# A change to a kernel

A Trainium2 kernel in raw Bass. Each change is traced through the code before it is run; then its result is given, and at the end why.

## The inputs

From the reference program:

~~~python
kernel_name = 'mk_conv_seq_d2_conv_nchw256_r2_c8f706'
~~~

The reference program's inputs, by name, type and shape:

~~~text
x: float32 [4, 128, 32, 32]
L0_conv_tm1_w: float32 [4, 128, 3, 3]
L0_conv_tm1_b: float32 [4]
L0_conv_tr1_w: float32 [2, 128, 3, 3]
L0_conv_tr1_b: float32 [2]
L0_conv_dcn1_w: float32 [128, 128, 3, 3]
L0_conv_bn1_g: float32 [128]
L0_conv_bn1_b: float32 [128]
L0_conv_tm2_w: float32 [4, 128, 3, 3]
L0_conv_tm2_b: float32 [4]
L0_conv_tr2_w: float32 [2, 128, 3, 3]
L0_conv_tr2_b: float32 [2]
L0_conv_dcn2_w: float32 [128, 128, 3, 3]
L0_conv_bn2_g: float32 [128]
L0_conv_bn2_b: float32 [128]
L1_conv_wq: float32 [16, 128]
L1_conv_bq: float32 [16]
L1_conv_wk: float32 [16, 128]
L1_conv_bk: float32 [16]
L1_conv_wv: float32 [128, 128]
L1_conv_bv: float32 [128]
L1_conv_gamma: float32 []
~~~

## The kernel

This version passes the check below. Parts that the changes do not touch are left out, as marked.

~~~python
import concourse.bass as bass
from concourse import mybir
from contextlib import ExitStack
def deform_resblock_attention(nc, x, tm_w, tm_b, tr_w, tr_b, dcn_w, bn_g, bn_b,
                              wq, bq, wk, bk, wv, bv, gamma, out, tables):
    f32, i32, bf16 = mybir.dt.float32, mybir.dt.int32, mybir.dt.bfloat16
    ALU, ACT, AX = mybir.AluOpType, mybir.ActivationFunctionType, mybir.AxisListType
    N, C, H, W = x.shape
    HW = H * W
    PIX = N * HW
    P = 128
    assert N * W == P and C == P
    KH = 3
    TAPS = KH * KH
    NOFF = 6
    BANK = 512
    TS = HW // P
    TROWS = P // W
    GTILES = BANK // P
    IGROUPS = TS // GTILES
    GROUPS = N * IGROUPS
    GT = TAPS * GTILES
    ITILES = IGROUPS * GT
    TILES = GROUPS * GT
    DENSE_FROM = TAPS // 2
    DENSE = [2] * GROUPS
    MOST = max(DENSE)
    GATHER = [[k for k in range(TAPS) if not DENSE_FROM <= k < DENSE_FROM + d] for d in DENSE]
    STEPS = [len(taps) for taps in GATHER]
    FIRST = [sum(STEPS[:g]) for g in range(GROUPS + 1)]
    BLOCKS = [(g, s) for g in range(GROUPS) for s in range(STEPS[g])]
    NB = len(BLOCKS)
# ... lines 33 to 38 stand in the diff
    ST_RING = 6
    SEL_RING = 3
    PARTS = 3
    HK = PARTS * W
    ROUND = 12582912.0
    REACH = P - W
    BN_EPS = 1e-5
    D = wq.shape[0]
    LAYERS = 2
    BV = LAYERS * NOFF
    GAM = BV + C
    ROWLEN = GAM + 1
# ... lines 51 to 54 left out
    with ExitStack() as ctx:
        def sb(name, shape, dt=f32):
            return ctx.enter_context(nc.sbuf_tensor(name, shape, dt))
        def sem(name):
            return ctx.enter_context(nc.semaphore(name))
        X = sb("X", [P, PIX])
        A = [sb(f"A{l}", [P, PIX]) for l in range(LAYERS)]
        XN = [X, A[1]]
        XT = sb("XT", [P, PIX // P, C])
        ZS = sb("ZS", [P, KH, TS, KH * NOFF])
        US = sb("US", [P, TS, KH, NOFF])
        OFT = sb("OFT", [P, N, TS, NOFF])
        band = sb("band", [P, KH, 2 * REACH + P])
        ident = band[:, 1, REACH:REACH + P]
        identb = sb("identb", [P, P], bf16)
        zeros = sb("zeros", [P, 4 * C])
        ones = sb("ones", [1, P])
        grid_i = sb("grid_i", [P, 2], i32)
        gridw = sb("gridw", [P, 1])
# ... lines 74 to 87 stand in the diff
        grid_w = sb("grid_w", [P, W])
        HP = sb("HP", [P, 2, MOST * GTILES, 2, PARTS, W], bf16)
        HS = sb("HS", [HK, 2, MOST, 2, BANK], bf16)
        SEL = sb("SEL", [P, QT + 1, P], bf16)
        ST = sb("ST", [P, ST_RING, BANK])
        CTD = sb("CTD", [P, BANK])
        V = sb("V", [P, V_RING, GTILES, C])
        U = sb("U", [P, V_RING, GTILES, C])
# ... lines 96 to 99 left out
        rowb = sb("rowb", [P, ROWLEN])
        bn = [sb(f"bn{l}", [P, 2]) for l in range(LAYERS)]
        stats = sb("stats", [P, GROUPS, 6])
        mv = sb("mv", [P, 2])
        nrm = sb("nrm", [P, 8])
# ... lines 105 to 114 stand in the diff
        qk_T = sb("qk_T", [P, 2, STACK])
        wv_T = sb("wv_T", [P, C])
        cols_row = sb("cols_row", [1, 6, STACK])
# ... lines 118 to 142 left out
        bank = [ctx.enter_context(nc.psum_tensor(f"bank{i}", [P, BANK], f32))[:] for i in range(2)]
        pair = [ctx.enter_context(nc.psum_tensor(f"pair{i}", [P, 2 * BANK], f32)) for i in range(3)]
# ... lines 145 to 150 left out
        conv_acc = pair[0][:, 0:BANK]
        dense_acc = pair[0][:, BANK:2 * BANK]
        hat_acc = pair[1][:, 0:BANK]
        job_acc = pair[1][:, BANK:2 * BANK]
# ... lines 155 to 160 stand in the diff
        small_in = sem("small_in")
        consts = sem("consts")
# ... lines 163 to 166 left out
        setup_cp = sem("setup_cp")
# ... lines 168 to 172 left out
        u_pe = sem("u_pe")
        u_act = sem("u_act")
        off_pe = sem("off_pe")
        off_ready = sem("off_ready")
        dve_step = sem("dve_step")
        rows_ready = sem("rows_ready")
        wgt_ready = sem("wgt_ready")
        table_out = [[sem(f"table_out{l}_{n}") for n in range(N)] for l in range(LAYERS)]
# ... lines 181 to 186 stand in the diff
        acc_cp = [sem(f"acc_cp{l}") for l in range(LAYERS)]
        acc_stats = [sem(f"acc_stats{l}") for l in range(LAYERS)]
        var_ready = sem("var_ready")
        root_ready = sem("root_ready")
        norm_ready = sem("norm_ready")
        xn_ready = sem("xn_ready")
# ... lines 193 to 215 left out
        hats_full = [sem(f"hats_full{l}") for l in range(LAYERS)]
        hats_rest = [sem(f"hats_rest{l}") for l in range(LAYERS)]
        hats_high = [sem(f"hats_high{l}") for l in range(LAYERS)]
        hats_mid = [sem(f"hats_mid{l}") for l in range(LAYERS)]
        hats_ready = [sem(f"hats_ready{l}") for l in range(LAYERS)]
        hats_turned = [sem(f"hats_turned{l}") for l in range(LAYERS)]
        hs_ready = [sem(f"hs_ready{l}") for l in range(LAYERS)]
        hx_mm = [sem(f"hx_mm{l}") for l in range(LAYERS)]
        hx_ready = [sem(f"hx_ready{l}") for l in range(LAYERS)]
        hy_mm = [sem(f"hy_mm{l}") for l in range(LAYERS)]
        st_ready = [sem(f"st_ready{l}") for l in range(LAYERS)]
# ... lines 227 to 233 stand in the diff
        MASKS = sum(p != "h" for p in Q_PARTS + K_PARTS) + (Q_PARTS + K_PARTS).count("l")
        def tile_cols(l, n, t):
            return XN[l][:, n * HW + t * P:n * HW + (t + 1) * P]
        AHEAD = 2
        TURN_AT = {n: 2 + 2 * (n - AHEAD) for n in range(AHEAD, N)}
        SUMS_AT = {n: TURN_AT[N - 1] + 2 + 3 * (n - AHEAD) for n in range(AHEAD, N)}
# ... lines 240 to 243 left out
        SUM_Y = {at + 2: n for n, at in SUMS_AT.items()}
        RELU = {at - 2: n for n, at in TURN_AT.items()}
        POSITIONS = max(SUM_Y) + 1
# ... lines 247 to 252 stand in the diff
        for g in range(GROUPS):
            assert sum(ROWS[g]) == QT * DENSE[g]
            for at, count in enumerate(ROWS[g]):
                done = sum(ROWS[g][:at])
                USED[FIRST[g] - (g > 0) + at] = [(g, y) for y in range(done, done + count)]
# ... lines 258 to 271 left out
        def casts_step(i):
            if i < 2:
                return 1, {0: "top", 1: "middle"}[i]
            g, s = BLOCKS[i]
# ... lines 276 to 281 stand in the diff
            return table(n).rearrange("r (e d c) -> (r e) d c", e=2, d=2)
        def turn_acc(n, half):
            return xt_acc[half] if n < AHEAD else job_acc
        def z_acc(n):
            return (hat_acc if n < AHEAD else job_acc)[:, 0:TS * TAPS * NOFF]
# ... lines 287 to 317 left out
        for half in range(2):
# ... lines 319 to 332 left out
        def keymax_pair(n, t):
            return pair[t % 2 if n == 0 else 0]
# ... lines 335 to 340 stand in the diff
                sp.dma_start(dcn_nat[m][:], dcn_w[m].rearrange("o c i j -> o (c i j)")).then_inc(dcnw_in[m], 16)
            def write_table(l, n):
                sp.wait_ge(xt_dve, l * N + n + 1)
                sp.wait_ge(xt_act, l * N + n + 1)
                for dy in range(2):
# ... lines 346 to 359 stand in the diff
            sp.dma_start(off_nat[1][0:4, :], tm_w[1].rearrange("o c i j -> o (c i j)")).then_inc(offw_in[1], 16)
            sp.dma_start(off_nat[1][4:6, :], tr_w[1].rearrange("o c i j -> o (c i j)")).then_inc(offw_in[1], 16)
            sp.dma_start(row[:, NOFF:NOFF + 4], tm_b[1].rearrange("(a n) -> a n", a=1)).then_inc(small_in, 16)
            sp.dma_start(row[:, NOFF + 4:NOFF + 6], tr_b[1].rearrange("(a n) -> a n", a=1)).then_inc(small_in, 16)
            for m in range(LAYERS):
                sp.dma_start(bn[m][:, 0:1], bn_g[m].rearrange("(n a) -> n a", a=1)).then_inc(small_in, 16)
                sp.dma_start(bn[m][:, 1:2], bn_b[m].rearrange("(n a) -> n a", a=1)).then_inc(small_in, 16)
            sp.dma_start(row[:, BV:BV + C], bv.rearrange("(a n) -> a n", a=1)).then_inc(small_in, 16)
            sp.dma_start(row[:, GAM:GAM + 1], gamma.rearrange("(a n) -> a n", a=1)).then_inc(small_in, 16)
            for j, b in enumerate((bq, bk)):
                sp.dma_start(cols_row[:, j, :].rearrange("a (b d) -> a b d", d=D),
                             b.rearrange("(a u d) -> a u d", a=1, u=1)
                             .broadcast_to([1, len(Q_PARTS), D])).then_inc(small_in, 16)
            for j, w in enumerate((wq, wk, wv)):
                sp.dma_start(qkv_nat[0:w.shape[0], j, :], w).then_inc(small_in, 16)
            for n in range(1, N):
                write_table(0, n)
            sp.wait_ge(turned[0], NB)
            for n in range(N):
                write_table(1, n)
            for n in range(N):
                for half in range(2):
                    sp.wait_ge(out_ready, n * 2 + half + 1)
                    sp.dma_start(out[n].rearrange("c h w -> c (h w)")[:, half * BANK:(half + 1) * BANK],
                                 OUT[:, half, :]).then_inc(out_dma[half], 16)
            for half in range(2):
                sp.wait_ge(out_dma[half], 16 * N)
        @block.gpsimd
        def _(pool):
            pool.memset(band[:], 0.0).then_inc(consts, 1)
            pool.wait_ge(consts, 1)
            for j in range(KH):
                pool.affine_select(out=band[:, j, :], in_=band[:, j, :], compare_op=ALU.not_equal, fill=1.0,
                                   base=REACH - (j - 1), pattern=[[-1, 2 * REACH + P]],
                                   channel_multiplier=1).then_inc(consts, 1)
            pool.wait_ge(consts, 1 + KH)
# ... lines 396 to 402 left out
            pool.iota(seli[:, QT, :].rearrange("p (y x) -> p y x", x=W), pattern=[[0, P // W], [1, W]], base=0,
                      channel_multiplier=0).then_inc(consts, 1)
            pool.wait_ge(consts, CONSTS)
            pool.tensor_copy(identb[:], ident).then_inc(identb_ready, 1)
            pool.wait_ge(identb_ready, 1)
            for l in range(LAYERS):
                pool.wait_ge(fill_out, 16 * FILLS)
                for i, (g, s) in enumerate(BLOCKS):
                    n = g // IGROUPS
                    if s == 0 and g % IGROUPS == 0:
                        pool.wait_ge(rows_ready, 3 * l + min(n, AHEAD) + 1)
# ... lines 414 to 416 left out
                    for r in range(GTILES):
                        if i >= UNITS:
                            pool.wait_ge(corner[l], GTILES * (i - UNITS) + r + 1)
# ... lines 420 to 425 left out
            pool.wait_ge(turned_cp[1], NB)
# ... lines 427 to 431 left out
        def _(act):
# ... lines 433 to 436 left out
            act.wait_ge(consts_dve, 2)
            act.sqrt(warm[:], ones[:, 0:1])
# ... lines 439 to 454 stand in the diff
                        act.wait_ge(table_out[0][n], 16 * 2)
                    act.copy(XT[:, n * TS + 4:(n + 1) * TS, :], turn_acc(n, 1)[:]).then_inc(xt_act, 1)
                def setup(i):
                    act.wait_ge(setup_pe, i + 1)
                    if i == 0:
                        act.copy(off_T[0][:], setup_acc(i)[:, 0:TAPS * NOFF])
                        act.copy(rowb[:, 0:NOFF], setup_acc(i)[:, 128:128 + NOFF])
                    elif i < 7:
                        m, third = divmod(i - 1, 3)
                        k0, k1 = (0, 4, 8, 9)[third:third + 2]
                        act.copy(dcn_T[m][:, k0:k1, :].rearrange("p k o -> p (k o)"), setup_acc(i)[:, 0:(k1 - k0) * P])
                    else:
                        act.copy(off_T[1][:], setup_acc(i)[:, 0:TAPS * NOFF])
                        act.copy(rowb[:, NOFF:ROWLEN], setup_acc(i)[:, 128:128 + ROWLEN - NOFF])
                        act.copy(wv_T[:], setup_acc(i)[:, 384:512])
                        act.copy(cols[:], setup_acc(i)[0:STACK, 60:66])
                        for j in range(2):
                            at = 320 + j * 32
                            act.copy(qk_T[:, j, :].rearrange("p (b d) -> p b d", d=D),
                                     setup_acc(i)[:, at:at + D].unsqueeze(1).broadcast_to([P, len(Q_PARTS), D]))
                    act.drain().then_inc(setup_cp, 1)
                if l:
                    act.wait_ge(norm_ready, 1)
# ... lines 478 to 498 stand in the diff
                    for r in rows:
                        tile = block_tile(i) + r
                        act.wait_ge(gathered[i % UNITS][r], gathers(l, i))
                        act.activation(V[:, i % V_RING, r, :], G[:, i % UNITS, r, 0:C], ACT.Copy,
                                       scale=wgt[:, tile:tile + 1, 0])
                        act.activation(U[:, i % V_RING, r, :], G[:, i % UNITS, r, 3 * C:4 * C], ACT.Copy,
                                       scale=wgt[:, tile:tile + 1, 3]).then_inc(scaled[l], 1)
                def hats_top(g):
# ... lines 507 to 509 left out
                    tiles = DENSE[g] * GTILES
                    act.copy(HP[:, g % 2, 0:tiles, :, 0, :].rearrange("p t a w -> p (t a) w"),
                             hatf[:, 0:tiles].rearrange("p t a w -> p (t a) w")).then_inc(hats_high[l], 1)
                def hats_middle(g):
                    act.wait_ge(hats_rest[l], g + 1)
                    tiles = DENSE[g] * GTILES
                    act.copy(HP[:, g % 2, 0:tiles, :, 1, :].rearrange("p t a w -> p (t a) w"),
                             hatr[:, 0:tiles].rearrange("p t a w -> p (t a) w")).then_inc(hats_mid[l], 1)
# ... lines 518 to 521 left out
                def column_copy(g, j):
# ... lines 523 to 526 left out
                    act.copy(HX[:, d % 2, :], hat_acc).then_inc(hx_ready[l], 1)
                def dense_copy(g, j):
                    d = TAP0[g] + j
                    act.wait_ge(dense_mm[l], QT * (d + 1))
                    if d:
                        act.wait_ge(dense_conv[l], d)
                    act.copy(CTD[:], dense_acc).then_inc(dense_cp[l], 1)
                def group_copy(g):
                    act.wait_ge(conv_mm[l], FIRST[g + 1])
                    act.copy(A[l][:, g * BANK:(g + 1) * BANK], conv_acc).then_inc(acc_cp[l], 1)
                hats_top(0)
                hats_middle(0)
                hats_copy(0, 0)
                column_copy(0, 0)
                act.wait_ge(wgt_ready, l * N + 1)
                scale(0, range(GTILES))
# ... lines 543 to 546 left out
                for i, (g, s) in enumerate(BLOCKS):
                    act.wait_ge(turned[l], i + 1)
                    if i >= 2:
                        act.wait_ge(conv_mm[l], i - 1)
                    act.copy(CT[:, i % 2, :], turn_bank).then_inc(turned_cp[l], 1)
                    if i + 3 < NB:
                        if BLOCKS[i + 3][1] == 0 and BLOCKS[i + 3][0] % IGROUPS == 0:
                            act.wait_ge(wgt_ready, l * N + BLOCKS[i + 3][0] // IGROUPS + 1)
# ... lines 555 to 584 left out
            def relu(n):
                for half in range(2):
                    own = slice(n * HW + half * BANK, n * HW + (half + 1) * BANK)
                    act.wait_ge(res_add, 2 * n + half + 1)
                    act.activation(F[:, own], F[:, own], ACT.Relu, bias=bn_shift).then_inc(f_ready, 1)
            def misc_copy(job):
                what, n, half = job
                if what in "qk":
# ... lines 593 to 596 left out
                    act.activation(qk32[:, j, half * BANK:(half + 1) * BANK], job_bank(job)[0:STACK], ACT.Identity,
                                   bias=cols[:, j:j + 1]).then_inc(qk_cp, 1)
# ... lines 599 to 607 left out
            def normalise(n):
# ... lines 609 to 611 left out
                for t in range(YD, TS):
                    act.activation(yT[:, t, :], out_tile(t)[:, 0:C], ACT.Copy,
                                   scale=einv[:, n, t:t + 1]).then_inc(y_act, 1)
# ... lines 615 to 651 left out
        def _(dve):
            steps = [0]
            def step(instruction):
                steps[0] += 1
                instruction.then_inc(dve_step, 1)
                dve.wait_ge(dve_step, steps[0])
# ... lines 658 to 667 left out
            dve.wait_ge(consts, CONSTS)
            step(dve.tensor_scalar(grid_i[:, 0:1], grid_i[:, 0:1], W - 1, None, ALU.bitwise_and))
            step(dve.tensor_scalar(grid_i[:, 1:2], grid_i[:, 1:2], W.bit_length() - 1, None,
                                   ALU.logical_shift_right))
            dve.tensor_copy(gridw[:], grid_i[:, 0:1])
# ... lines 673 to 714 stand in the diff
                step(last)
                for e in range(2):
                    last = dve.tensor_scalar(hat[:, e], hat[:, e], 1.0, -1.0, ALU.min, ALU.add)
                step(last)
                for s, (dy, dx) in enumerate(CORNERS):
                    last = dve.tensor_tensor(wgt[:, tiles, s], hat[:, dy, 0], hat[:, dx, 1], ALU.mult)
                last.then_inc(wgt_ready, 1)
            for l in range(LAYERS):
                def xt_copy(n):
                    dve.wait_ge(xt_pe, 2 * (l * N + n) + 1)
# ... lines 725 to 747 stand in the diff
                dve.wait_ge(wgt_ready, l * N + 1)
                def corner_sums(i):
                    for r in range(GTILES):
                        tile = block_tile(i) + r
                        dve.wait_ge(gathered[i % UNITS][r], gathers(l, i))
                        dve.wait_ge(scaled[l], GTILES * i + r + 1)
                        for corner_no, to in ((1, V), (2, U)):
                            last = dve.scalar_tensor_tensor(
# ... lines 756 to 761 stand in the diff
                    hat2 = hatf[:, 0:tiles].rearrange("p t a w -> p (t a) w")
                    step(dve.tensor_tensor(
                        hatf[:, 0:tiles],
                        pos[:, :, at:at + tiles].rearrange("p a t -> p t a").unsqueeze(3)
# ... lines 766 to 768 left out
                    dve.tensor_scalar(hat2, hat2, 1.0, -1.0, ALU.min, ALU.add).then_inc(hats_full[l], 1)
                def hats_split(g):
                    tiles = DENSE[g] * GTILES
                    dve.wait_ge(hats_full[l], g + 1)
                    dve.wait_ge(hats_high[l], g + 1)
                    dve.tensor_tensor(hatr[:, 0:tiles].rearrange("p t a w -> p (t a) w"),
                                      hatf[:, 0:tiles].rearrange("p t a w -> p (t a) w"),
                                      HP[:, g % 2, 0:tiles, :, 0, :].rearrange("p t a w -> p (t a) w"),
                                      ALU.subtract).then_inc(hats_rest[l], 1)
                def hats_last(g):
                    tiles = DENSE[g] * GTILES
                    dve.wait_ge(hats_rest[l], g + 1)
                    dve.wait_ge(hats_mid[l], g + 1)
                    dve.tensor_tensor(HP[:, g % 2, 0:tiles, :, 2, :].rearrange("p t a w -> p (t a) w"),
                                      hatr[:, 0:tiles].rearrange("p t a w -> p (t a) w"),
                                      HP[:, g % 2, 0:tiles, :, 1, :].rearrange("p t a w -> p (t a) w"),
                                      ALU.subtract).then_inc(hats_ready[l], 1)
                def product(g, y):
# ... lines 787 to 792 left out
                    dve.tensor_tensor(ST[:, all_y % ST_RING, :], sel_acc[all_y % SEL_RING], HX[:, d % 2, :],
                                      ALU.mult).then_inc(st_ready[l], 1)
                def group_stats(g):
                    dve.wait_ge(acc_cp[l], g + 1)
                    dve.bn_stats(stats[:, g, :], A[l][:, g * BANK:(g + 1) * BANK]).then_inc(acc_stats[l], 1)
                hats_first(0)
                hats_split(0)
                hats_last(0)
                corner_sums(0)
# ... lines 802 to 807 stand in the diff
                    for now in USED.get(i + 1, ()):
                        product(*now)
                    if more:
                        if BLOCKS[i + 2][1] == 0 and BLOCKS[i + 2][0] % IGROUPS == 0:
                            dve.wait_ge(wgt_ready, l * N + BLOCKS[i + 2][0] // IGROUPS + 1)
# ... lines 813 to 818 stand in the diff
                    if what == "split":
                        hats_split(made)
                    if what == "last":
                        hats_last(made)
# ... lines 823 to 850 stand in the diff
                for half in range(2):
                    own = slice(n * HW + half * BANK, n * HW + (half + 1) * BANK)
                    dve.scalar_tensor_tensor(F[:, own], F[:, own], bn_scale, X[:, own], ALU.mult,
                                             ALU.add).then_inc(res_add, 1)
            def take_high(n, j):
                dve.wait_ge(part_cast, 4 * n + j + 1)
                dve.scalar_tensor_tensor(resid[:, j, :], parts[:, j, :], cols[:, 2 + j:3 + j], qk32[:, j, :],
                                         ALU.mult, ALU.add).then_inc(resid_ready, 1)
            def take_middle(n, j):
                dve.wait_ge(part_cast, 4 * n + 2 + j + 1)
                dve.scalar_tensor_tensor(stacks[0:STACK, n, j, :], parts[:, j, :], cols[:, 4 + j:5 + j],
                                         resid[:, j, :], ALU.mult, ALU.add).then_inc(stack_ready, 1)
# ... lines 863 to 866 left out
            def split_max(n):
# ... lines 868 to 872 left out
                dve.tensor_tensor(nmax_p[:, b, 2, :], nmax_r[:, b, :], nmax_p[:, b, 1, :],
                                  ALU.subtract).then_inc(max_split, 1)
            def normalise(n):
# ... lines 876 to 878 left out
                for t in range(0, TS, 3):
                    tiles = min(3, TS - t)
                    sums = out_acc[t // 3][:, 0:tiles * (C + 1)].rearrange("p (t c) -> p t c", c=C + 1)[:, :, C]
                    dve.reciprocal(einv[:, n, t:t + tiles], sums).then_inc(einv_ready, 1)
                dve.wait_ge(einv_ready, 3 * (n + 1))
                for t in range(YD):
                    dve.tensor_scalar(yT[:, t, :], out_tile(t)[:, 0:C], einv[:, n, t:t + 1], None,
                                      ALU.mult).then_inc(y_ready, 1)
# ... lines 887 to 935 left out
        def _(pe):
            def transposes(bank_cols, tiles):
                for j, tile in enumerate(tiles):
                    last = pe.transpose(bank_cols[:, j * P:(j + 1) * P], tile, ident)
                return last
            def warm_up(count, to=bank[0]):
                for _ in range(count):
# ... lines 943 to 949 stand in the diff
                        if half:
                            pe.wait_ge(xt_dve, l * N + n + 1)
                        elif n > AHEAD:
                            pe.wait_ge(xt_act, l * N + n)
                    elif l * N + n:
                        pe.wait_ge((xt_dve, xt_act)[half], l * N + n)
# ... lines 956 to 966 stand in the diff
                        if l * N + n:
                            pe.wait_ge(z_act, l * N + n)
                        if n == AHEAD:
                            pe.wait_ge(xt_act, l * N + N)
                        elif n > AHEAD:
                            pe.wait_ge(off_ready, l * N + n)
                        elif l and n == 0:
                            pe.wait_ge(hx_ready[0], NT)
                    for t in range(4 * half, 4 * half + 4):
                        last = pe.matmul(z_acc(n)[:, t * TAPS * NOFF:(t + 1) * TAPS * NOFF], tile_cols(l, n, t),
                                         off_T[l][:], start=True, stop=True)
                    if half:
                        last.then_inc(z_pe, 1)
                def sum_x(n):
                    pe.wait_ge(z_act, l * N + n + 1)
                    if l * N + n:
                        pe.wait_ge(off_ready, l * N + n)
                    for j in range(KH):
                        last = pe.matmul(u_acc, band[:, j, REACH:REACH + P], ZS[:, j, :, :].rearrange("p t j -> p (t j)"),
                                         start=(j == 0), stop=(j == KH - 1))
# ... lines 987 to 993 stand in the diff
                                         band[:, 1, REACH + by:REACH + by + P], US[:, t0 + other:t1 + other, dy + 1, :],
                                         start=(j == 0), stop=(j == len(moves) - 1))
                    last.then_inc(off_pe, 1)
                def setup(i):
                    if i:
                        pe.wait_ge(setup_cp, i)
                    if i == 4:
                        pe.wait_ge(off_ready, N)
                    if i in (0, SETUPS - 1):
                        m = min(i, 1)
                        pe.wait_ge(offw_in[m], 16 * 2)
                        w = off_nat[m][:].rearrange("o (c y x) -> o x y c", x=KH, y=KH)
                        for k in range(TAPS):
                            pe.transpose(setup_acc(i)[:, k * NOFF:(k + 1) * NOFF], w[:, k // KH, k % KH, :],
                                         ident[0:NOFF, 0:NOFF])
                    if i == 0:
                        pe.wait_ge(bias_in, 16 * 2)
                        pe.wait_ge(consts_dve, 2)
                        last = pe.matmul(setup_acc(i)[:, 128:128 + NOFF], ones[:], row[:, 0:NOFF], start=True, stop=True)
                    elif i < SETUPS - 1:
                        m, third = divmod(i - 1, 3)
                        pe.wait_ge(dcnw_in[m], 16)
                        w = dcn_nat[m][:].rearrange("o (c k) -> o k c", k=TAPS)
                        last = transposes(setup_acc(i), [w[:, k, :] for k in range(*(0, 4, 8, 9)[third:third + 2])])
                    else:
                        pe.wait_ge(small_in, 16 * SMALL)
                        pe.wait_ge(consts_dve, 2 + MASKS)
                        for j in range(6):
                            pe.matmul(setup_acc(i)[0:STACK, 60 + j:61 + j], cols_row[:, j, :], ones[:, 0:1],
                                      start=True, stop=True)
                        pe.matmul(setup_acc(i)[:, 128:128 + ROWLEN - NOFF], ones[:], row[:, NOFF:ROWLEN],
                                  start=True, stop=True)
                        pe.transpose(setup_acc(i)[:, 320:320 + D], qkv_nat[0:D, 0, :], ident[0:D, 0:D])
                        pe.transpose(setup_acc(i)[:, 352:352 + D], qkv_nat[0:D, 1, :], ident[0:D, 0:D])
# ... lines 1028 to 1068 stand in the diff
                        pe.wait_ge(hats_ready[l], g + 1)
                    if TAP0[g] + j:
                        pe.wait_ge(hx_ready[l], TAP0[g] + j)
                    else:
                        pe.wait_ge(z_act, l * N + AHEAD)
                    to = hat_acc.bitcast(bf16)[0:HK, :].rearrange("q (a t p) -> q a t p", a=2, t=GTILES)
# ... lines 1075 to 1164 left out
            def misc_job(job):
                what, n, half = job
                to = job_bank(job)
# ... lines 1168 to 1284 left out
~~~

## The check

Each version is built for the chip and then run in the instruction-level simulator with its race detector on. The run must end, and the outputs must be finite and agree with the reference within bounds. A version can fail by a data race, a semaphore race, a deadlock, NaN or inf, wrong values, a read of memory that it has not written, or a refusal by the build. The simulator fills memory that was never written with NaN and refuses most reads of bytes that still belong to an earlier tile. The race detector takes semaphore waits and drains, with what follows from them, as order. Queue order serves between TensorE's matmuls and transposes, except in the row-tile case below; on another engine it does not order a compute instruction's write after an earlier compute instruction's read, whatever the distance. It also counts as data races, when nothing orders them, two engines on one PSUM bank and 32-partition quadrant, reads included; two matmuls from different row tiles of one tiling mode into one bank and quadrant; and two Pool instructions in which different Q7 cores both read or both write the same 16 partitions, the cores being counted from each operand's start partition. A wait on an engine's compute instruction covers its earlier compute instructions. Most reads of SBUF or PSUM bytes last written under another tensor's name are refused, padding included.

## Change 1, to the kernel above

~~~diff
--- before.py
+++ after.py
@@ -33,6 +33,7 @@
     TAP0 = [sum(DENSE[:g]) for g in range(GROUPS + 1)]
     NT = TAP0[GROUPS]
     QT = TS
+    ADD_STEPS = (1, 3, 5)
     CORNERS = [(0, 0), (1, 0), (0, 1), (1, 1)]
     UNITS = 4
     V_RING = 4
@@ -74,14 +75,15 @@
         gridr = sb("gridr", [P, 1])
         tile_i = sb("tile_i", [P, TS], i32)
         gridh = sb("gridh", [P, TS])
-        base = sb("base", [P, 2, N * TS])
-        rowpos = sb("rowpos", [P, 2, KH, N * TS])
+        grid_off = sb("grid_off", [P, TS, NOFF])
+        start = [sb(f"start{l}", [P, TS, NOFF]) for l in range(LAYERS)]
+        part_off = sb("part_off", [P, TS, NOFF])
         pos = sb("pos", [P, 2, TILES])
         low = sb("low", [P, 2, TILES])
         dist = sb("dist", [P, 2, 2, ITILES])
         hat = sb("hat", [P, 2, 2, ITILES])
         wgt = sb("wgt", [P, TILES, 4])
-        rowf = sb("rowf", [P, TILES])
+        lowx = sb("lowx", [P, TILES])
         rowi = sb("rowi", [P, TILES], i32)
         G = sb("G", [P, UNITS, GTILES, 4 * C])
         grid_wi = sb("grid_wi", [P, W], i32)
@@ -105,10 +107,9 @@
         veps = nrm[:, 0:1]
         root = nrm[:, 1:2]
         rinv = nrm[:, 2:3]
-        sq = nrm[:, 3:4]
         corr = nrm[:, 4:5]
+        negmean = nrm[:, 6:7]
         bn_scale = nrm[:, 5:6]
-        mscale = nrm[:, 6:7]
         bn_shift = nrm[:, 7:8]
         warm = sb("warm", [1, 1])
         qkv_nat = sb("qkv_nat", [P, 3, C])
@@ -155,6 +156,7 @@
         u_acc = job_acc[:, 0:TS * KH * NOFF]
         off_acc = job_acc[:, TS * KH * NOFF:TS * (KH + 1) * NOFF]
         x_in = [sem(f"x_in{n}") for n in range(N)]
+        x_half = sem("x_half")
         offw_in = [sem(f"offw_in{l}") for l in range(LAYERS)]
         bias_in = sem("bias_in")
         dcnw_in = [sem(f"dcnw_in{m}") for m in range(LAYERS)]
@@ -181,6 +183,7 @@
         gathered = [[sem(f"gathered{u}_{r}") for r in range(GTILES)] for u in range(UNITS)]
         scaled = [sem(f"scaled{l}") for l in range(LAYERS)]
         corner = [sem(f"corner{l}") for l in range(LAYERS)]
+        halves_added = [sem(f"halves_added{l}") for l in range(LAYERS)]
         turned = [sem(f"turned{l}") for l in range(LAYERS)]
         turned_cp = [sem(f"turned_cp{l}") for l in range(LAYERS)]
         conv_mm = [sem(f"conv_mm{l}") for l in range(LAYERS)]
@@ -227,7 +230,8 @@
         dense_mm = [sem(f"dense_mm{l}") for l in range(LAYERS)]
         dense_cp = [sem(f"dense_cp{l}") for l in range(LAYERS)]
         dense_conv = [sem(f"dense_conv{l}") for l in range(LAYERS)]
-        CONSTS = 1 + KH + 7
+        BAND = 1 + KH + 2
+        CONSTS = BAND + 5
         SMALL = 2 * LAYERS + 9
         TABLE_AT = [0] + [(n - 1) * HW for n in range(1, N)]
         FILLS = 2 * 2
@@ -247,6 +251,7 @@
         WEIGHTS = {6: 1, POSITIONS + 1: 2, POSITIONS + 3: 3}
         LATE_SETUP = {POSITIONS + 1 + i: 4 + i for i in range(4)}
         SETUPS = 8
+        GRID_AT = max(LATE_SETUP) + 4
         assert POSITIONS < FIRST[3] and max(WEIGHTS) + 3 < FIRST[4]
         ROWS = [[2, 3, 3, 3, 3, 2] if g == 0 else [2, 2, 2, 2, 3, 3, 2] for g in range(GROUPS)]
         USED = {}
@@ -276,6 +281,8 @@
             if g + 2 >= GROUPS:
                 return None, None
             return g + 2, {3: "top", 5: "middle"}.get(s)
+        def added(i):
+            return sum(s in ADD_STEPS for g, s in BLOCKS[:i])
         def table(n):
             return tables[min(n, 1)][0:((N - 1 if n else 1) * HW + W) // 2, :]
         def pixels(n):
@@ -335,6 +342,10 @@
         block = ctx.enter_context(nc.Block())
         @block.sync
         def _(sp):
+            def load_first():
+                for half, done in enumerate((x_in[0], x_half)):
+                    sp.dma_start(X[:, half * BANK:(half + 1) * BANK],
+                                 x[0].rearrange("c h w -> c (h w)")[:, half * BANK:(half + 1) * BANK]).then_inc(done, 16)
             def load_image(n):
                 sp.dma_start(X[:, n * HW:(n + 1) * HW], x[n].rearrange("c h w -> c (h w)")).then_inc(x_in[n], 16)
             def load_dcn(m):
@@ -346,14 +357,14 @@
                     first = TABLE_AT[n] + W - dy * W
                     sp.dma_start(pixels(n)[first:first + HW, dy, :].rearrange("(t p) c -> p t c", p=P),
                                  XT[:, n * TS:(n + 1) * TS, :]).then_inc(table_out[l][n], 16)
-            load_image(0)
+            load_first()
             sp.wait_ge(consts_dve, 1)
             for n in (0, 1):
                 sp.dma_start(pixels(n)[0:W, 0, :], zeros[0:W, 0:C]).then_inc(fill_out, 16)
                 sp.dma_start(pixels(n)[(N - 1 if n else 1) * HW:, 1, :], zeros[0:W, 0:C]).then_inc(fill_out, 16)
+            write_table(0, 0)
+            load_image(1)
             load_dcn(0)
-            load_image(1)
-            write_table(0, 0)
             load_image(2)
             load_image(3)
             load_dcn(1)
@@ -439,16 +450,19 @@
             for l in range(LAYERS):
                 def relu_input(n):
                     if l:
-                        own = slice(n * HW, (n + 1) * HW)
-                        act.activation(XN[1][:, own], A[0][:, own], ACT.Relu, bias=bn_shift,
-                                       scale=bn_scale).then_inc(xn_ready, 1)
+                        parts_of = 1 if n else 2
+                        for part in range(parts_of):
+                            own = slice(n * HW + part * BANK, n * HW + (part + 1) * HW // parts_of)
+                            act.activation(XN[1][:, own], A[0][:, own], ACT.Relu, bias=bn_shift,
+                                           scale=bn_scale).then_inc(xn_ready, 1)
                 def z_copy(n):
                     act.wait_ge(z_pe, l * N + n + 1)
                     act.copy(ZS[:].rearrange("p x t j -> p t x j"),
                              z_acc(n).rearrange("p (t x j) -> p t x j", t=TS, x=KH)).then_inc(z_act, 1)
                 def u_copy(n):
                     act.wait_ge(u_pe, l * N + n + 1)
-                    act.copy(US[:].rearrange("p t y j -> p (t y j)"), u_acc).then_inc(u_act, 1)
+                    act.copy(US[:, :, 0::2, :], u_acc.rearrange("p (t y j) -> p t y j", y=KH, j=NOFF)[:, :, 0::2, :]) \
+                        .then_inc(u_act, 1)
                 def xt_copy(n):
                     act.wait_ge(xt_pe, 2 * (l * N + n) + 2)
                     if l:
@@ -478,21 +492,18 @@
                     act.wait_ge(acc_cp[0], GROUPS)
                 relu_input(0)
                 if l == 0:
-                    xt_copy(0)
                     setup(0)
-                    z_copy(0)
-                    u_copy(0)
-                    for i in range(1, 4):
-                        setup(i)
-                else:
-                    xt_copy(0)
-                    z_copy(0)
-                    u_copy(0)
+                xt_copy(0)
+                z_copy(0)
+                u_copy(0)
                 for n in range(1, AHEAD):
                     relu_input(n)
                     xt_copy(n)
                     z_copy(n)
                     u_copy(n)
+                if l == 0:
+                    for i in range(1, 4):
+                        setup(i)
                 def scale(i, rows):
                     if rows[0] == 0 and i >= V_RING:
                         act.wait_ge(turned[l], i - V_RING + 1)
@@ -673,42 +684,44 @@
             dve.tensor_copy(gridr[:], grid_i[:, 1:2])
             dve.tensor_copy(grid_w[:], grid_wi[:])
             step(dve.tensor_copy(gridh[:], tile_i[:]))
+            dve.memset(grid_off[:], 0.0)
             step(dve.tensor_scalar(gridh[:], gridh[:], gridr[:], None, ALU.add))
+            dve.tensor_scalar(grid_w[:], grid_w[:], -0.5, None, ALU.add)
+            dve.tensor_scalar(grid_off[:, :, 4], gridh[:], -0.5, None, ALU.add)
+            step(dve.tensor_scalar(grid_off[:, :, 5], grid_off[:, :, 5], gridw[:], -0.5, ALU.add, ALU.add))
+            def bias_and_grid(l):
+                return dve.tensor_tensor(start[l][:], grid_off[:], rowb[:, l * NOFF:(l + 1) * NOFF].unsqueeze(1)
+                                         .broadcast_to([P, TS, NOFF]), ALU.add)
             def tile_range(n0, n1):
                 return slice(n0 * ITILES, n1 * ITILES)
             def positions(n0, n1):
                 tiles = tile_range(n0, n1)
-                off = OFT[:, n0:n1, :, :].rearrange("p n t j -> p j (n t)")
-                cur = slice(n0 * TS, n1 * TS)
-                dve.tensor_tensor(base[:, 0, cur].rearrange("p (n t) -> p n t", t=TS), OFT[:, n0:n1, :, 4],
-                                  gridh[:].unsqueeze(1).broadcast_to([P, n1 - n0, TS]), ALU.add)
-                step(dve.tensor_scalar(base[:, 1, cur], off[:, 5], gridw[:], None, ALU.add))
-                dve.tensor_tensor(rowpos[:, :, 0, cur], base[:, :, cur], off[:, 0:4:2], ALU.subtract)
-                dve.tensor_copy(rowpos[:, :, 1, cur], base[:, :, cur])
-                step(dve.tensor_tensor(rowpos[:, :, 2, cur], base[:, :, cur], off[:, 0:4:2], ALU.add))
+                off = OFT[:, n0:n1, :, :].rearrange("p n t j -> p j (n t)").rearrange("p j (g i) -> p j g i", i=GTILES)
+                dst = pos[:, :, tiles].rearrange("p a (g e d i) -> p a d e g i", e=KH, d=KH, i=GTILES)
+                dve.tensor_tensor(dst[:, :, 1, 0], off[:, 4:6], off[:, 0:4:2], ALU.subtract)
+                dve.tensor_copy(dst[:, :, 1, 1], off[:, 4:6])
+                step(dve.tensor_tensor(dst[:, :, 1, 2], off[:, 4:6], off[:, 0:4:2], ALU.add))
                 for a in range(2):
-                    src = rowpos[:, a, :, cur].rearrange("p e (g i) -> p e g i", i=GTILES)
-                    cross = off[:, 2 * a + 1].rearrange("p (g i) -> p g i", i=GTILES).unsqueeze(1) \
-                        .broadcast_to([P, KH, (n1 - n0) * IGROUPS, GTILES])
-                    dst = pos[:, a, tiles].rearrange("p (g e d i) -> p d e g i", e=KH, d=KH, i=GTILES)
-                    dve.tensor_tensor(dst[:, 0], src, cross, ALU.subtract)
-                    dve.tensor_copy(dst[:, 1], src)
-                    last = dve.tensor_tensor(dst[:, 2], src, cross, ALU.add)
+                    cross = off[:, 2 * a + 1].unsqueeze(1).broadcast_to([P, KH, (n1 - n0) * IGROUPS, GTILES])
+                    dve.tensor_tensor(dst[:, a, 0], dst[:, a, 1], cross, ALU.subtract)
+                    last = dve.tensor_tensor(dst[:, a, 2], dst[:, a, 1], cross, ALU.add)
                 step(last)
             def sample_rows(n0, n1):
                 tiles = tile_range(n0, n1)
-                step(dve.tensor_scalar(low[:, :, tiles], pos[:, :, tiles], -0.5, 0.0, ALU.add, ALU.max))
-                step(dve.tensor_scalar(low[:, :, tiles], low[:, :, tiles], float(H - 2), ROUND, ALU.min, ALU.add))
-                step(dve.tensor_scalar(low[:, :, tiles], low[:, :, tiles], -ROUND, None, ALU.add))
-                step(dve.scalar_tensor_tensor(rowf[:, tiles], low[:, 0, tiles], float(W), low[:, 1, tiles],
-                                              ALU.mult, ALU.add))
+                step(dve.tensor_scalar(low[:, :, tiles], pos[:, :, tiles], ROUND, ROUND, ALU.add, ALU.max))
+                dve.tensor_scalar(low[:, 0, tiles], low[:, 0, tiles], ROUND + H - 2, -ROUND, ALU.min, ALU.add)
                 for n in range(n0, n1):
                     own = tile_range(n, n + 1)
-                    last = dve.tensor_scalar(rowi[:, own], rowf[:, own], float(TABLE_AT[n] + W), None, ALU.add)
-                last.then_inc(rows_ready, 1)
+                    last = dve.tensor_scalar(lowx[:, own], low[:, 1, own], ROUND + W - 2,
+                                             float(TABLE_AT[n] + W) - ROUND, ALU.min, ALU.add)
+                step(last)
+                dve.scalar_tensor_tensor(rowi[:, tiles], low[:, 0, tiles], float(W), lowx[:, tiles],
+                                         ALU.mult, ALU.add).then_inc(rows_ready, 1)
+                step(dve.tensor_scalar(low[:, 1, tiles], low[:, 1, tiles], ROUND + W - 2, -ROUND, ALU.min, ALU.add))
             def bilinear_weights(n):
                 tiles = tile_range(n, n + 1)
-                step(dve.tensor_tensor(dist[:, 0], pos[:, :, tiles], low[:, :, tiles], ALU.subtract))
+                step(dve.scalar_tensor_tensor(dist[:, 0], pos[:, :, tiles], 0.5, low[:, :, tiles], ALU.add,
+                                              ALU.subtract))
                 step(dve.tensor_scalar(dist[:, 1], dist[:, 0], -1.0, None, ALU.add))
                 for e in range(2):
                     last = dve.scalar_tensor_tensor(hat[:, e], dist[:, e], -1.0, dist[:, e], ALU.mult, ALU.max)
@@ -725,23 +738,27 @@
                     if l:
                         dve.wait_ge(table_out[0][n], 16 * 2)
                     dve.tensor_copy(XT[:, n * TS:n * TS + 4, :], turn_acc(n, 0)[:]).then_inc(xt_dve, 1)
-                def add_bias(n):
+                def offsets(n):
+                    dve.wait_ge(u_pe, l * N + n + 1)
+                    step(dve.tensor_tensor(part_off[:], u_acc.rearrange("p (t y j) -> p t y j", y=KH, j=NOFF)[:, :, 1],
+                                           start[l][:], ALU.add))
                     dve.wait_ge(off_pe, l * N + n + 1)
-                    dve.tensor_tensor(OFT[:, n, :, :], off_acc.rearrange("p (t j) -> p t j", j=NOFF),
-                                      rowb[:, l * NOFF:(l + 1) * NOFF].unsqueeze(1).broadcast_to([P, TS, NOFF]),
+                    dve.tensor_tensor(OFT[:, n, :, :], off_acc.rearrange("p (t j) -> p t j", j=NOFF), part_off[:],
                                       ALU.add).then_inc(off_ready, 1)
+                dve.wait_ge(setup_cp, SETUPS if l else 1)
+                if l == 0:
+                    step(bias_and_grid(0))
                 xt_copy(0)
                 if l == 0:
                     dve.tensor_scalar(SEL[:], seli[:], gridw[:], None, ALU.is_equal).then_inc(sel_ready, 1)
-                dve.wait_ge(setup_cp, SETUPS if l else 1)
-                add_bias(0)
+                offsets(0)
                 dve.wait_ge(off_ready, l * N + 1)
                 positions(0, 1)
                 sample_rows(0, 1)
                 bilinear_weights(0)
                 for n in range(1, AHEAD):
                     xt_copy(n)
-                    add_bias(n)
+                    offsets(n)
                 dve.wait_ge(off_ready, l * N + AHEAD)
                 positions(1, AHEAD)
                 sample_rows(1, AHEAD)
@@ -756,6 +773,11 @@
                                 to[:, i % V_RING, r, :], G[:, i % UNITS, r, corner_no * C:(corner_no + 1) * C],
                                 wgt[:, tile:tile + 1, corner_no], to[:, i % V_RING, r, :], ALU.mult, ALU.add)
                         last.then_inc(corner[l], 1)
+                def add_halves(i):
+                    if BLOCKS[i][1] in ADD_STEPS:
+                        dve.wait_ge(corner[l], GTILES * (i + 1))
+                        dve.tensor_tensor(V[:, i % V_RING], V[:, i % V_RING], U[:, i % V_RING], ALU.add) \
+                            .then_inc(halves_added[l], 1)
                 def hats_first(g):
                     tiles = DENSE[g] * GTILES
                     at = g * GT + DENSE_FROM * GTILES
@@ -802,6 +824,7 @@
                 for now in USED[0]:
                     product(*now)
                 corner_sums(1)
+                add_halves(1)
                 hats_first(1)
                 for i, (g, s) in enumerate(BLOCKS):
                     more = i + 2 < NB
@@ -813,6 +836,8 @@
                         corner_sums(i + 2)
                     if s == 1 and g:
                         group_stats(g - 1)
+                    if more:
+                        add_halves(i + 2)
                     made, what = hats_step(i)
                     if what == "first":
                         hats_first(made)
@@ -823,28 +848,31 @@
                     if i in TURN_FIRST:
                         xt_copy(TURN_FIRST[i])
                     if i in SUM_Y:
-                        add_bias(SUM_Y[i])
+                        offsets(SUM_Y[i])
                     if i == POSITIONS:
                         dve.wait_ge(off_ready, (l + 1) * N)
                         positions(AHEAD, N)
                         sample_rows(AHEAD, N)
                     if i in WEIGHTS:
                         bilinear_weights(WEIGHTS[i])
-                group_stats(GROUPS - 1)
+                    if l == 0 and i == GRID_AT:
+                        dve.wait_ge(setup_cp, SETUPS)
+                        step(bias_and_grid(1))
+                dve.wait_ge(conv_mm[l], NB)
+                dve.bn_stats(stats[:, GROUPS - 1, :], conv_acc).then_inc(acc_stats[l], 1)
                 dve.wait_ge(acc_stats[l], GROUPS)
                 step(dve.bn_aggr(mv[:], stats[:].rearrange("p g s -> p (g s)")))
                 dve.tensor_scalar(veps, mv[:, 1:2], BN_EPS, None, ALU.add).then_inc(var_ready, 1)
+                step(dve.tensor_scalar(negmean, mv[:, 0:1], -1.0, None, ALU.mult))
                 dve.wait_ge(small_in, 16 * SMALL)
                 dve.wait_ge(root_ready, l + 1)
                 dve.wait_ge(var_ready, l + 1)
                 step(dve.reciprocal(rinv, root))
-                step(dve.tensor_tensor(sq, rinv, rinv, ALU.mult))
-                step(dve.tensor_tensor(corr, sq, veps, ALU.mult))
+                step(dve.scalar_tensor_tensor(corr, rinv, veps, rinv, ALU.mult, ALU.mult))
                 step(dve.tensor_scalar(corr, corr, -0.5, 1.5, ALU.mult, ALU.add))
-                step(dve.tensor_tensor(rinv, rinv, corr, ALU.mult))
-                step(dve.tensor_tensor(bn_scale, rinv, bn[l][:, 0:1], ALU.mult))
-                step(dve.tensor_tensor(mscale, mv[:, 0:1], bn_scale, ALU.mult))
-                dve.tensor_tensor(bn_shift, bn[l][:, 1:2], mscale, ALU.subtract).then_inc(norm_ready, 1)
+                step(dve.scalar_tensor_tensor(bn_scale, corr, rinv, bn[l][:, 0:1], ALU.mult, ALU.mult))
+                dve.scalar_tensor_tensor(bn_shift, bn_scale, negmean, bn[l][:, 1:2], ALU.mult,
+                                         ALU.add).then_inc(norm_ready, 1)
             dve.wait_ge(norm_ready, LAYERS)
             dve.wait_ge(acc_cp[1], GROUPS)
             def add_residual(n):
@@ -943,7 +971,7 @@
                     pe.matmul(to, zeros[:, 0:P], zeros[:], start=True, stop=True)
             pe.wait_ge(consts_dve, 1)
             warm_up(3)
-            pe.wait_ge(consts, CONSTS)
+            pe.wait_ge(consts, BAND)
             for l in range(LAYERS):
                 def turn_input(n, half):
                     if n >= AHEAD:
@@ -956,11 +984,11 @@
                     if l and n == 0:
                         pe.wait_ge(st_ready[0], QT * NT)
                     transposes(turn_acc(n, half), [tile_cols(l, n, 4 * half + j) for j in range(4)]).then_inc(xt_pe, 1)
-                def image_in(n):
+                def image_in(n, half=1):
                     if l == 0:
-                        pe.wait_ge(x_in[n], 16)
+                        pe.wait_ge(x_half if n == 0 and half else x_in[n], 16)
                     else:
-                        pe.wait_ge(xn_ready, n + 1)
+                        pe.wait_ge(xn_ready, n + half + 1)
                 def products(n, half):
                     if half == 0:
                         image_in(n)
@@ -987,7 +1015,7 @@
                     last.then_inc(u_pe, 1)
                 def sum_y(n):
                     pe.wait_ge(u_act, l * N + n + 1)
-                    moves = [(0, 0, 0), (-1, -W, 0), (1, W, 0), (-1, P - W, -1), (1, W - P, 1)]
+                    moves = [(-1, -W, 0), (1, W, 0), (-1, P - W, -1), (1, W - P, 1)]
                     for j, (dy, by, other) in enumerate(moves):
                         t0, t1 = max(0, -other), TS - max(0, other)
                         last = pe.matmul(off_acc.rearrange("p (t j) -> p t j", j=NOFF)[:, t0:t1, :],
@@ -1028,41 +1056,34 @@
                         last = pe.transpose(setup_acc(i)[:, 384:512], qkv_nat[:, 2, :], ident)
                     last.then_inc(setup_pe, 1)
                 if l == 0:
-                    image_in(0)
-                    turn_input(0, 0)
-                    turn_input(0, 1)
                     setup(0)
-                    pe.wait_ge(setup_cp, 1)
-                    products(0, 0)
-                    products(0, 1)
-                    sum_x(0)
-                    sum_y(0)
-                    for i in range(1, 4):
-                        setup(i)
-                else:
-                    image_in(0)
-                    turn_input(0, 0)
-                    turn_input(0, 1)
-                    products(0, 0)
-                    products(0, 1)
-                    sum_x(0)
-                    sum_y(0)
-                for n in range(1, AHEAD):
-                    image_in(n)
-                    turn_input(n, 0)
-                    turn_input(n, 1)
+                for n in range(AHEAD):
+                    for half in range(2):
+                        image_in(n, half)
+                        turn_input(n, half)
+                    if l == 0 and n == 0:
+                        pe.wait_ge(setup_cp, 1)
                     products(n, 0)
                     products(n, 1)
                     sum_x(n)
                     sum_y(n)
+                if l == 0:
+                    for i in range(1, 4):
+                        setup(i)
                 def turn(i):
-                    pe.wait_ge(corner[l], GTILES * (i + 1))
+                    by_dve = BLOCKS[i][1] in ADD_STEPS
+                    if by_dve:
+                        pe.wait_ge(halves_added[l], added(i + 1))
+                    else:
+                        pe.wait_ge(corner[l], GTILES * (i + 1))
                     if i:
                         pe.wait_ge(turned_cp[l], i)
                     for r in range(GTILES):
                         to = turn_bank[:, r * P:(r + 1) * P]
-                        pe.matmul(to, V[:, i % V_RING, r, :], ident, start=True, stop=False, is_transpose=True)
-                        last = pe.matmul(to, U[:, i % V_RING, r, :], ident, start=False, stop=True, is_transpose=True)
+                        last = pe.matmul(to, V[:, i % V_RING, r, :], ident, start=True, stop=by_dve, is_transpose=True)
+                        if not by_dve:
+                            last = pe.matmul(to, U[:, i % V_RING, r, :], ident, start=False, stop=True,
+                                             is_transpose=True)
                     last.then_inc(turned[l], 1)
                 def turn_hats(g, j):
                     if j == 0:
~~~

### Trace

1. The hunks, in order.
- `ADD_STEPS = (1, 3, 5)`: new constant.
- `base`, `rowpos`, `rowf` go; `grid_off`, `start[l]`, `part_off`, `lowx` come.
- `sq`, `mscale` go; `negmean` is `nrm[:, 6:7]`.
- Semaphores `x_half` and `halves_added[l]` come.
- `BAND = 1 + KH + 2 = 6`, `CONSTS = BAND + 5 = 11`; `GRID_AT`; `added(i)`.
- SP: image 0 arrives in two halves; `write_table(0, 0)` moves before `load_image(1)` and `load_dcn(0)`.
- ACT: `relu_input(0)` in two parts; `u_copy` takes only y = 0 and 2; `setup(0)` precedes `xt_copy(0)`, and `setup(1..3)` follow image 1.
- DVE: grid constants, `bias_and_grid`, `positions`, `sample_rows` and the weights are rewritten; `add_bias` becomes `offsets`; `add_halves` is new; the last `bn_stats` reads `conv_acc`; the normalisation is shortened.
- PE: waits `BAND`; `image_in` by half; `sum_y` loses its zero move; setups reordered; `turn` takes one or two matmuls.

2. Constants. The old `CONSTS` was 1 + 3 + 7 = 11, as now. PE needs `band`, done at count 6 = 1 + KH + 2, and a wait on a Pool compute instruction covers its earlier ones, so 6 implies the band is complete. `ones` still has `consts_dve` waits in `setup`. This closes.

3. SP order. Can `write_table(0, 0)` block loads it depends on? It needs `xt_dve` and `xt_act` at 1. DVE first waits `setup_cp >= 1`, so PE `setup(0)` must have `offw_in[0]` and `bias_in`. SP's printed list issues only `off_nat[1]` and the layer-1 biases, so the layer-0 loads are issued in lines left out on another queue. Image 0 is loaded first by `load_first`. `dcnw_in` and `x_in[1]` are needed only after image 0's turns. The fill DMAs need `consts_dve`. No cycle appears in the printed lines.

4. Image halves. In layer 0, `image_in(0, 0)` waits `x_in[0]` and `image_in(0, 1)` waits `x_half`; `products(0, 0)` calls the default half 1, and both have then been waited for. In layer 1, `relu_input(0)` increments `xn_ready` twice: half 0 waits 1, half 1 waits 2. Image n ≥ 1 gives total n + 2; `image_in(1, 0)` waits 2, reached already by image 0's second part. So `turn_input(1, 0)` may be asked to read `XN[1][:, HW:]` before its ReLU. The call is `image_in(n, half)` with n=1, half=0, value n + half + 1 = 2, whereas image 1's increment is the third. Does another wait cover it? `turn_input(1, 0)` waits `xt_dve >= l*N + 1`, an increment from DVE's `xt_copy(0)`, which says nothing of ACT's `relu_input(1)`. However, PE has before it run `sum_y(0)`, behind `u_act` for image 0, and ACT issues `relu_input(1)` only after `u_copy(0)`. So the ReLU of image 1 is after, not before, that wait. Nothing printed orders the transposes of half 0 after it. This is a read-after-write race in layer 1, unless `turn_input`'s left-out line adds one; the hunk context shows its body nearly whole, and `xt_act` is waited for half 1 with value l*N + n, which is image 0's copy. A first finding, in layer 1.

5. `offsets(0)`, the new read of `u_acc`. PE `sum_x(0)` ends with `last.then_inc(u_pe, 1)`. Two engines wait for that same count:
`act.wait_ge(u_pe, l * N + n + 1)` then `act.copy(US[:, :, 0::2, :], u_acc...)`;
`dve.wait_ge(u_pe, l * N + n + 1)` then `dve.tensor_tensor(part_off[:], u_acc...[:, :, 1], start[l][:], ALU.add)`.
`u_acc = job_acc[:, 0:TS * KH * NOFF]` is one region of one bank, `pair[1][:, BANK:2 * BANK]`, all 128 partitions. The columns differ (y = 1 against y = 0, 2), but the Trainium skill's PSUM page counts a collision by bank and quadrant, disjoint columns and read against read included. At n = 0, l = 0 both waits are for 1. Does anything order them? ACT's copy increments `u_act`, which DVE does not wait for; DVE's `step` increments `dve_step`, which is DVE's own. DVE's next wait is `off_pe`, after its read. So neither read is ordered with the other.

6. The write after it. PE `sum_y(0)` starts with `pe.wait_ge(u_act, l * N + n + 1)` and writes `off_acc = job_acc[:, TS * KH * NOFF:TS * (KH + 1) * NOFF]`, the same bank. That wait covers ACT's read only. DVE's read of `u_acc` may still be running as PE writes `off_acc`: a second unordered pair of engines on this bank. Previously DVE's `add_bias` read only `off_acc` there, after `off_pe`, so its access was ordered after ACT and PE; the new read leaves that chain.

7. The last statistics. `dve.wait_ge(conv_mm[l], NB)` then `dve.bn_stats(stats[:, GROUPS - 1, :], conv_acc)`. ACT `group_copy(GROUPS - 1)` waits `conv_mm[l]` at `FIRST[GROUPS] = NB`, then reads `conv_acc`. Same count, same bank `pair[0][:, 0:BANK]`, no `acc_cp` wait on DVE any more. The old version needed `acc_cp` for the last `acc_stats`, so ACT could not wait for the final `acc_stats` before that copy. Another read-read pair of the same kind, later in the run.

8. `add_halves`. It waits `corner[l] >= GTILES * (i + 1)`, so both V and U are final; `turn` waits `halves_added[l] >= added(i + 1)`. For blocks 0 to 6 of group 0, added(2) = 1, added(4) = 2, added(6) = 3, matching increments in block order. The V slot is rewritten by ACT only after `turned`, which follows. U's slot too. In steps not in `ADD_STEPS` the two-matmul path stays. This closes.

9. Arithmetic. ROUND + H − 2 with ROUND = 1.5·2^23 is an exact integer. Offsets carry −0.5 through `grid_off`, hats add 0.5 back through `dist`, and `grid_w` has −0.5 too, so hats see the same difference. `part_off` carries bias plus the y = 1 term dropped from `moves`. Column 5 of `grid_off` is zero from `memset` one `step` earlier. In the normalisation, rinv²·veps, then corr·rinv·gain, and shift = bias − mean·scale agree with the old lines. `start[1]` is written at `GRID_AT` after `setup_cp` reaches 8. No wrong value appears.

10. Weighing. Steps 5 and 6 are met first, at image 0 of layer 0: ACT and DVE read one PSUM bank after the same count with no order, and PE then writes the bank without waiting for DVE. This holds on every schedule, as no semaphore joins them. Steps 7 and 4 add later races of the same class. No build refusal or deadlock was found in the printed lines. The forecast is a data race on the `job_acc` bank.

Verdict before the run: it fails with a data race (chance of passing: 4 in 100).

### Result

The version failed with a data race.

~~~text
PsumBankConflict: PSUM bank conflict (core 0): Activation READ(pair1) and the earlier DVE READ(pair1) both use PSUM bank 5, partitions 0-31, and nothing orders them: the earlier instruction is DVE instruction #26 and engine Activation is only synchronized with DVE instructions through #2.
Prior Instruction I-4885 : DVE TensorTensor wait:S[u_pe]>=1 out=[dt.float32@part_off_set:[[48, 128], [1, 48]]] in=[dt.float32@pair1_set+518:[[1024, 128], [18, 8], [1, 6]], dt.float32@start0_set:[[48, 128], [1, 48]]] op=AluOpType.add  update:S[dve_step]++1
Current Instruction I-2384 : ACT TensorCopy wait:S[u_pe]>=1 out=[dt.float32@US_set:[[144, 128], [18, 8], [12, 2], [1, 6]]] in=[dt.float32@pair1_set+512:[[1024, 128], [18, 8], [12, 2], [1, 6]]]  update:S[u_act]++1
~~~

## Trying a fix

Steps 5 and 6 found it: DVE #26 reads y = 1 of `pair1`, ACT I-2384 reads y = 0 and 2 of bank 5, both after `u_pe` 1. DVE should read ACT's SBUF copy, since reads of the bank then stay chained. Steps 7 and 4 are mended too.

~~~diff
--- before.py
+++ after.py
@@ -462,6 +462,5 @@
                 def u_copy(n):
                     act.wait_ge(u_pe, l * N + n + 1)
-                    act.copy(US[:, :, 0::2, :], u_acc.rearrange("p (t y j) -> p t y j", y=KH, j=NOFF)[:, :, 0::2, :]) \
-                        .then_inc(u_act, 1)
+                    act.copy(US[:].rearrange("p t y j -> p (t y j)"), u_acc).then_inc(u_act, 1)
                 def xt_copy(n):
                     act.wait_ge(xt_pe, 2 * (l * N + n) + 2)
@@ -545,4 +544,6 @@
                 def group_copy(g):
                     act.wait_ge(conv_mm[l], FIRST[g + 1])
+                    if g == GROUPS - 1:
+                        act.wait_ge(acc_stats[l], GROUPS)
                     act.copy(A[l][:, g * BANK:(g + 1) * BANK], conv_acc).then_inc(acc_cp[l], 1)
                 hats_top(0)
@@ -740,7 +741,6 @@
                     dve.tensor_copy(XT[:, n * TS:n * TS + 4, :], turn_acc(n, 0)[:]).then_inc(xt_dve, 1)
                 def offsets(n):
-                    dve.wait_ge(u_pe, l * N + n + 1)
-                    step(dve.tensor_tensor(part_off[:], u_acc.rearrange("p (t y j) -> p t y j", y=KH, j=NOFF)[:, :, 1],
-                                           start[l][:], ALU.add))
+                    dve.wait_ge(u_act, l * N + n + 1)
+                    step(dve.tensor_tensor(part_off[:], US[:, :, 1, :], start[l][:], ALU.add))
                     dve.wait_ge(off_pe, l * N + n + 1)
                     dve.tensor_tensor(OFT[:, n, :, :], off_acc.rearrange("p (t j) -> p t j", j=NOFF), part_off[:],
@@ -989,5 +989,5 @@
                         pe.wait_ge(x_half if n == 0 and half else x_in[n], 16)
                     else:
-                        pe.wait_ge(xn_ready, n + half + 1)
+                        pe.wait_ge(xn_ready, n + 2 if n else half + 1)
                 def products(n, half):
                     if half == 0:
~~~

`u_act` orders the copy before DVE's SBUF read, and the next write of `US` follows through `off_ready` and `u_pe`. The last `group_copy` waits for `acc_stats`, which needs only `conv_mm` and earlier copies, so no cycle shows. `image_in(1, 0)` now waits for count 3. The reordered setups and their banks rest partly on left-out lines; a fault hidden there is the main risk. Chance of passing: 77 in 100.

The patched version passed the check.

The run confirms that the four edits together pass the check; none was tested alone, and the patched version was not run on a chip. The patch cures the fault by taking DVE's read of the y = 1 columns out of the bank, to ACT's SBUF copy, and it gives the pairs of steps 7 and 4 the order they lacked. ACT again copies the y = 1 columns, DVE's first sum waits for that copy, and the last `group_copy` can no longer overlap the last `bn_stats`. The printed code shows no other place to mend.

## Why change 1 failed

Two engines in one PSUM bank and 32-partition quadrant need an order between them, even for two reads of disjoint columns; the check and the Trainium skill's PSUM page both give this rule. Before the change DVE's bias add came after `off_pe`, hence after `u_act`.

A run on a chip could go wrong: the skill page reports that overlapping ScalarE and VectorE reads there raise `PSUM_COLLISION` and mostly return wrong data. Whether these two overlap was not run.

The trace in hindsight. The forecast was right; step 5 decided it, and step 6 rightly added the unordered write of `sum_y`. Step 10 is right that the absence of order holds on every schedule. It is loose in calling step 4's race "of the same class": that one is a read after a write in SBUF, not a PSUM bank conflict. Step 4's arithmetic holds, and the patched version waits `n + 2 if n else half + 1`, so 3 for image 1. Step 7's pair is also ordered there, by the wait for `acc_stats[l]` at `GROUPS`. The failing run reported neither, since its message names only the first conflict. Step 3 leaned partly on left-out lines. Step 4 is wrong that `turn_input` has a left-out line: the kernel and the diff together print the whole function, so nothing hidden there could have ordered the read.

To carry over. When a change gives a second engine a read or a write of a PSUM bank, check that something orders the two engines wherever they share the bank and a 32-partition quadrant, even for two reads of disjoint columns. Two waits for the same count do not order the instructions that they release.
